# A change to a kernel

A Trainium2 kernel in Tile. Each change is traced through the code before it is run; then its result is given, and at the end why.

## The inputs

From the reference program:

~~~python
kernel_name = 'mk_prb_d1_jaxref_r2_013e1a'
_drawn_inputs = setup_inputs
def setup_inputs(seed: int=0):
    np.random.seed(seed)
    _w = jnp.asarray
    def _L0_attn_setup():
        import jax, jax.numpy as jnp
        import numpy as np
        H = 2048
        D = H // 4
        key = jax.random.key(seed)
        k1, k2, k3, k4, k5 = jax.random.split(key, 5)
        x = jax.random.normal(k1, (4, 2048, H), dtype=jnp.float32)
        s_in = 1.0 / np.sqrt(H)
        Wqkv = jax.random.normal(k2, (H, 3 * D), dtype=jnp.float32) * s_in
        bqkv = jax.random.normal(k3, (3 * D,), dtype=jnp.float32) * 0.01
        Wo = jax.random.normal(k4, (D, H), dtype=jnp.float32) * (1.0 / np.sqrt(D))
        bo = jax.random.normal(k5, (H,), dtype=jnp.float32) * 0.01
        return {'x': x, 'Wqkv': Wqkv, 'bqkv': bqkv, 'Wo': Wo, 'bo': bo}
    _L0_attn_in = _L0_attn_setup()
    def _L0_ffn_setup():
        import jax, jax.numpy as jnp
        import numpy as np
        IN_F = 2048
        OUT_F = 2048
        RANK = 8
        NUM_EXPERTS = 64
        TOP_K = 16
        ROUTER_DIM = 16
        ALPHA = 32
        SCALING = ALPHA / TOP_K
        BOTTLENECK = NUM_EXPERTS * RANK
        key = jax.random.key(seed)
        ks = jax.random.split(key, 5)
        x = jax.random.normal(ks[0], (4, 2048, IN_F), dtype=jnp.float32)
        bound_a = float(np.sqrt(6.0 / IN_F))
        A_w = jax.random.uniform(ks[1], (BOTTLENECK, IN_F), jnp.float32, -bound_a, bound_a)
        B_w = jax.random.normal(ks[2], (OUT_F, BOTTLENECK), dtype=jnp.float32) * 0.02
        Wq_w = jax.random.normal(ks[3], (ROUTER_DIM, IN_F), dtype=jnp.float32) * 0.02
        keys = jax.random.normal(ks[4], (NUM_EXPERTS, ROUTER_DIM), dtype=jnp.float32) * 0.01
        return {'x': x, 'A_w': A_w, 'B_w': B_w, 'Wq_w': Wq_w, 'keys': keys}
    _L0_ffn_in = _L0_ffn_setup()
    _d = {'L0_attn_x': _L0_attn_in['x'], 'L0_attn_Wqkv': _L0_attn_in['Wqkv'], 'L0_attn_bqkv': _L0_attn_in['bqkv'], 'L0_attn_Wo': _L0_attn_in['Wo'], 'L0_attn_bo': _L0_attn_in['bo'], 'L0_ffn_A_w': _L0_ffn_in['A_w'], 'L0_ffn_B_w': _L0_ffn_in['B_w'], 'L0_ffn_Wq_w': _L0_ffn_in['Wq_w'], 'L0_ffn_keys': _L0_ffn_in['keys']}
    _x0 = _d['L0_attn_x']
    _d['L0_attn_x'] = jax.random.normal(jax.random.fold_in(jax.random.key(seed), 1), (2, 2048, 2048), dtype=_x0.dtype)
    del _x0
    return _d
def setup_inputs(seed=0):
    import zlib
    import numpy as np
    out = dict(_drawn_inputs(seed))
    spreads = {}
    factors = {'L0_attn_bqkv': 5.802, 'L0_attn_bo': 5.737}
    for name, (base, spread) in spreads.items():
        noise = np.random.default_rng([zlib.crc32(name.encode()), seed]).standard_normal(out[name].shape)
        drawn = base * np.exp(spread * noise) if base else spread * noise
        out[name] = jnp.asarray(drawn.astype(out[name].dtype))
    for name, factor in factors.items():
        out[name] = (out[name] * factor).astype(out[name].dtype)
    return out
~~~

## The kernel

This version passes the check below. Parts that the changes do not touch are left out, as marked.

~~~python
from contextlib import ExitStack
import concourse.bass as bass
import concourse.tile as tile
from concourse import mybir
from concourse.masks import make_identity
from concourse._compat import with_exitstack
F32 = mybir.dt.float32
FR = mybir.dt.float32r
AF = mybir.ActivationFunctionType
ALU = mybir.AluOpType
AX = mybir.AxisListType
PSUM = bass.MemoryType.PSUM
DRAM = bass.MemoryType.DRAM
P = 128
C = 2048
NCH = C // P
D = 512
ND = D // P
NE = 64
RANK = 8
RD = 16
TOPK = 16
T = 512
NT = T // P
VH = (D + RD) // 2
EPS = 1e-5
SCALE = 1.0 / (512.0 ** 0.5)
LOW = -3.0e38
def raw(ap):
    return ap.bitcast(F32)
class Ring:
    def __init__(self, pool, *tags):
        self.pool, self.tags, self.n = pool, tags, 0
    def __call__(self, shape, dtype, name):
# ... lines 35 to 39 left out
        whole = self.pool.tile([shape[0], n], dtype, name=name, tag=t, bufs=1)
# ... lines 41 to 46 left out
PASSES = ((1, 0), (0, 1), (0, 0))
@with_exitstack
def attn_ffn_kernel(ctx: ExitStack, tc, x, xT, wq, wv, wob, bqk, bv, bo, keysT, out):
    nc = tc.nc
    NTOK = x.shape[0]
    SEQ = 2048
    NB = NTOK // T
    BPB = SEQ // T
    NK = SEQ // P
    HC = NCH // 2
    NFP = 6
    dram = ctx.enter_context(tc.tile_pool(name="scratch", bufs=1, space=DRAM))
    const = ctx.enter_context(tc.tile_pool(name="const", bufs=1))
    sb = ctx.enter_context(tc.tile_pool(name="sb", bufs=1))
    psum = ctx.enter_context(tc.tile_pool(name="psum", bufs=1, space=PSUM))
    def big(*js):
        return Ring(sb, *(f"B{j}" for j in js))
    def wide(*js):
        return Ring(sb, *(f"G{j}" for j in js))
    def half(*js):
        return Ring(sb, *(f"H{j}" for j in js))
    def mid(*js):
        return Ring(sb, *(f"h{j}" for j in js))
    order = [(f"B{j}", 1024) for j in range(37)] + [(f"G{j}", 17 * 64) for j in range(10)]
    order += [(f"h{j}", 9 * 64) for j in range(4)] + [(f"H{j}", 512) for j in range(9)]
    for tag, words in order:
        sb.tile([P, words], F32, name=f"slot{tag}", tag=tag, bufs=1)
    def acc():
        return psum.tile([P, T], F32, name="acc", tag="acc", bufs=7)
    def misc(shape=None):
        return psum.tile(shape or [P, T], F32, name="misc", tag="misc", bufs=1)
    ident = const.tile([P, P], F32, name="ident")
    make_identity(nc, ident)
    nhalf = const.tile([P, NT], F32, name="nhalf")
    nc.gpsimd.memset(nhalf, -0.5)
    last = {}
    def behind(*keys):
        ctx_ = ExitStack()
        for k in keys:
            ctx_.enter_context(tc.issue_after(last[k].ins))
        return ctx_
    def split_hi(hi, src):
        return nc.scalar.copy(hi, src)
    def split_lo(lo, src, hi, eng=None):
        return (eng or nc.vector).tensor_tensor(lo, src, raw(hi), ALU.subtract)
    def product(ps, st, mv, first, end):
        for n, (a_, b_) in enumerate(PASSES):
            last["pe"] = nc.tensor.matmul(
                ps, st(a_), mv(b_), start=first and n == 0, stop=end and n == 2
            )
    def scratch(name, n):
        return [dram.tile([P, 2, T], F32, name=f"{name}{j}") for j in range(n)]
    q_d, k_d = ([scratch(f"{c}_d{i}_", 2) for i in range(NB)] for c in "qk")
    qs_d = [scratch(f"qs_d{j}_", 4) for j in range(NB // 2)]
    kp_d = [
        [dram.tile([P, 2, n, 2, 2, P], F32, name=f"kp_d{kb}_{s}") for s, n in enumerate((2, 2, 2, 1))]
# ... lines 103 to 105 left out
    oz_d = [dram.tile([2, ND, P, T], F32, name=f"oz_d{i}") for i in range(NB)]
    sq_d = [[dram.tile([P, HC * P], F32, name=f"sq_d{k}_{fp}") for fp in range(NFP)] for k in range(4)]
    sv_d = [[dram.tile([P, HC // 2, VH], F32, name=f"sv_d{k}_{g}") for g in range(2)] for k in range(4)]
    tw_d = [[dram.tile([P, 2, 2, T], F32, name=f"tw_d{p}_{kk}") for kk in range(ND)] for p in range(2)]
    def oz_at(i, kind, c):
        return oz_d[i][c // 2, 2 * kind + c % 2]
    pending = []
    def store(dst, src):
        pending.append((dst, src))
    def flush():
        for dst, src in pending:
            last["store"] = nc.sync.dma_start(dst, src)
        pending.clear()
# ... lines 119 to 131 left out
    bv_sb = const.tile([P, ND], F32, name="bv_sb")
    kblk = const.tile([P, NT, NE], F32, name="kblk")
    bqk_sb = const.tile([P, 2 * ND], F32, name="bqk_sb")
    def constants():
        nc.sync.dma_start(bqk_sb, bqk)
        nc.sync.dma_start(bv_sb, bv)
        nc.gpsimd.memset(kblk, 0.0)
        for t in range(NT):
            nc.sync.dma_start(kblk[32 * t : 32 * t + RD, t, :], keysT)
    def rstd(dst, var, n):
        ve = const.tile([P, NT], F32, name="ve", bufs=2)
        nc.vector.tensor_scalar(ve[:, :n], var, EPS, None, ALU.add)
        nc.gpsimd.tensor_tensor(dst, ve[:, :n], nhalf[:, :n], ALU.pow)
    def row_stats(mv, xs, parts, st):
        for xt in xs:
            for h in range(xt.shape[1] // 512):
                nc.vector.bn_stats(st[:, parts, :], xt[:, h * 512 : (h + 1) * 512])
                parts += 1
        if parts == 4:
            nc.vector.bn_aggr(mv, st)
        return parts
    def stats_steps(i, r, cols, out):
        v, tiles = {}, {}
        per = C // cols
        def load(k):
            if k < NT * per:
                t, c = divmod(k, per)
                tiles[k] = r([P, cols], F32, "xs")
                r0 = i * T + t * P
                with behind("hi"):
                    nc.scalar.dma_start(tiles[k], x[r0 : r0 + P, c * cols : (c + 1) * cols])
        def rows(k):
            t, c = divmod(k, per)
            if k == 0:
                v["mv"] = const.tile([P, NT, 2], F32, name="mv", bufs=2)
                for n in range(len(r.tags) - 2):
                    load(n)
            if c == 0:
                v["st"] = const.tile([P, 4, 6], F32, name="st6", bufs=2)
                v["parts"] = 0
            load(k + len(r.tags) - 2)
            v["parts"] = row_stats(v["mv"][:, t, :], [tiles[k]], v["parts"], v["st"])
        def chain():
            mr = v["mr"] = const.tile([P, 2, NT], F32, name="mr", bufs=2)
            nc.vector.tensor_copy(mr[:, 0, :], v["mv"][:, :, 0])
            rstd(mr[:, 1, :], v["mv"][:, :, 1], NT)
        def spread_out():
            pt = misc([2 * NT, P])
            nc.tensor.transpose(pt, v["mr"].rearrange("p a t -> p (a t)"), ident)
            ts = const.tile([2 * NT, P], F32, name="ts", bufs=1)
            nc.scalar.copy(ts, pt)
            sd = dram.tile([2 * NT, P], F32, name=f"sd{i}")
# ... lines 184 to 192 left out
    def norm(i, mb):
        xn = []
        for c in range(NCH):
            xc = r_xc([P, T], F32, "xc")
            nc.sync.dma_start(xc, xT[c * P : (c + 1) * P, i * T : (i + 1) * T])
            nc.vector.tensor_tensor(xc, xc, mb[:, 0, :], ALU.subtract)
            nc.vector.tensor_tensor(xc, xc, mb[:, 1, :], ALU.mult)
            xh = r_xh([P, 2, T], FR, "xh")
            split_hi(xh[:, 0, :], xc)
            split_lo(xh[:, 1, :], xc, xh[:, 0, :])
            xn.append(xh)
        return xn
    def weights(src, shape, eng=None, queue=None, ring=None):
        ws = (ring or r_ws)([P, *shape], F32, "ws")
        issued = (queue or nc.sync).dma_start(ws, src)
        if queue is None:
            last["sp"] = issued
        wh = r_wh([P, 2, *shape], FR, "wh")
        last["hi"] = split_hi(wh[:, 0], ws)
        last["dve"] = split_lo(wh[:, 1], ws, wh[:, 0], eng)
        return wh
    def values_out(i, t, h, r, qr, ps, u=None):
        n0 = RD if h == 0 else 0
        at = 0 if h == 0 else VH - RD
        vs = r([P, 2, VH], FR, "vs")
        if u is None:
            v = ps
            if h == 0:
                nc.scalar.copy(qr[:, t, :RD], ps[:, :RD])
        else:
            v = raw(vs[:, 1, :])
            nc.vector.tensor_tensor(v[:, n0:], ps[:, n0:VH], u[:, n0:], ALU.add)
        last["ev"] = split_hi(vs[:, 0, n0:], v[:, n0:VH])
        split_lo(vs[:, 1, n0:], v[:, n0:VH], vs[:, 0, n0:])
        store(v_d[i][t][:, :, at : at + VH - n0], raw(vs[:, :, n0:]))
    def wv_piece(h, c2, eng=None, queue=None, ring=None):
        ch, cc = divmod(2 * c2, HC)
        return weights(wv[h, ch, :, cc : cc + 2, :], [2, VH], eng, queue, ring)
    def router_in():
        qr = const.tile([P, NT, 32], F32, name="qr", bufs=1)
        nc.gpsimd.memset(qr, 0.0)
        return qr
    def values(i, xn, steps):
        qr = router_in()
# ... lines 237 to 256 left out
    def first_block():
        xs0 = [r_xs, r_xs, r_xs] + [big(j) for j in range(16, 21)]
        xn = [r_xh([P, 2, T], FR, "xh") for c in range(NCH)]
        rows, mv = {}, const.tile([P, NT, 2], F32, name="mv", bufs=2)
        rs = const.tile([P, NT], F32, name="rs")
        nm = const.tile([P, NT], F32, name="nm")
        def load(t, cols):
            rows[t] = [xs0[2 * t + c]([P, 1024], F32, "xs") for c in range(2)]
            for c in range(2):
                for h in range(1024 // cols):
                    a = h * cols
                    (nc.scalar if t == 0 and c else nc.sync).dma_start(
                        rows[t][c][:, a : a + cols],
                        x[t * P : (t + 1) * P, c * 1024 + a : c * 1024 + a + cols],
                    )
        def normal(t):
            st = const.tile([P, 4, 6], F32, name="st6", bufs=2)
            row_stats(mv[:, t, :], rows[t], 0, st)
            last["nm"] = nc.vector.tensor_scalar(nm[:, t : t + 1], mv[:, t, 0:1], -1.0, None, ALU.mult)
            rstd(rs[:, t : t + 1], mv[:, t, 1:2], 1)
        def scale(t):
            for n in range(4):
                c, h = divmod(n, 2)
                v = rows[t][c][:, h * 512 : (h + 1) * 512]
                if n < 3:
                    last["row"] = nc.vector.tensor_scalar(
                        v, v, mv[:, t, 0:1], rs[:, t : t + 1], ALU.subtract, ALU.mult
                    )
                else:
                    nc.scalar.activation(v, v, AF.Identity, bias=nm[:, t : t + 1])
                    last["mul"] = nc.scalar.mul(v, v, rs[:, t : t + 1])
        def turn(t, g0=0, g1=NCH // 4):
            sl = slice(t * P, (t + 1) * P)
            for g in range(g0, g1):
                pt = acc()
                for j in range(4):
                    c = 4 * g + j
                    k = (c % 8) * P
                    nc.tensor.transpose(pt[:, j * P : (j + 1) * P], rows[t][c // 8][:, k : k + P], ident)
                for part in range(2):
                    for j in range(4):
                        hi, lo = (xn[4 * g + j][:, a, sl] for a in range(2))
                        pj = pt[:, j * P : (j + 1) * P]
                        if part == 0:
                            split_hi(hi, pj)
                        else:
                            last["row"] = split_lo(lo, pj, hi)
        r_w0 = Ring(sb, "h0", "h1", "h2", "h3", "B25", "B26", "B32", "B33")
        def mul(ps, wh, t, c2):
            sl = slice(t * P, (t + 1) * P)
            for cc in range(2):
                c = 2 * c2 + cc
                product(
                    ps[:, :VH], lambda a: xn[c][:, a, sl], lambda b: wh[:, b, cc, :],
                    c == 0, c == NCH - 1,
                )
# ... lines 313 to 322 left out
        def pieces(n):
            with behind("row", "nm", "mul"):
                while len(wh) < n:
                    eng = nc.gpsimd if 2 <= len(wh) < 5 else None
                    wh.append(wv_piece(0, len(wh), eng, ring=r_w0))
        pieces(1)
        turn(0, 0, 2)
        pieces(3)
        turn(0, 2, 4)
        pieces(5)
        load(1, 1024)
        ps = [acc() for t in range(NT)]
        for t in range(NT):
            if t + 1 < NT:
                with behind("row"):
                    normal(t + 1)
            if t == 0:
                pieces(6)
                load(2, 1024)
            for c2 in range(N2):
                if t + 1 < NT and c2 == 2:
# ... lines 344 to 348 left out
                if t + 1 < NT and c2 == 6:
                    with behind("pe"):
                        turn(t + 1)
                mul(ps[t], wh[c2], t, c2)
        qr = router_in()
        for t in range(NT):
            with behind("row"):
                values_out(0, t, 0, r_ev, qr, ps[t])
        flush()
        ps = [acc() for t in range(NT)]
        for c2 in range(N2):
            w = wv_piece(1, c2)
            for t in range(NT):
                mul(ps[t], w, t, c2)
        for t in range(NT):
            values_out(0, t, 1, r_ev, qr, ps[t])
        return xn, qr
    def router(qr):
        pt = misc([P, P])
        nc.tensor.transpose(pt, qr.rearrange("p t r -> p (t r)"), ident)
        qT = r_qT([P, P], F32, "qT")
        nc.scalar.copy(qT, pt)
        return qT
    def choose(qT):
# ... lines 373 to 377 left out
        sc = r_sc([P, NT, NE], F32, "sc")
        nc.scalar.copy(sc, psc)
        wk = r_wk([P, NT, NE], F32, "wk")
        m8 = const.tile([P, NT, 2, 8], F32, name="m8")
# ... lines 382 to 389 left out
        nc.scalar.activation(sc, sc, AF.Exp)
        nc.vector.scalar_tensor_tensor(wk, wk, LOW, sc, ALU.is_equal, ALU.mult)
        sm = const.tile([P, NT], F32, name="sm")
        nc.vector.tensor_reduce(sm, wk, AX.X, ALU.add)
        nc.vector.reciprocal(sm, sm)
        nc.vector.tensor_scalar(sm, sm, 2.0, None, ALU.mult)
        nc.vector.tensor_tensor(
            wk, wk, sm.unsqueeze(2).to_broadcast([P, NT, NE]), ALU.mult
        )
        return wk
    def gates(i, wk):
# ... lines 401 to 407 left out
        gd = dram.tile([NE, RANK, T], F32, name=f"gd{i}")
# ... lines 409 to 414 left out
    def gate(gf, n):
        g = r_g([P, T], F32, "g")
        nc.sync.dma_start(g, gf[n * P : (n + 1) * P, :])
        return g
    def feature_out(i, f, ps, gx, u=None):
        kind, n = divmod(f, ND)
        if kind < 2:
# ... lines 422 to 428 left out
        else:
# ... lines 430 to 435 left out
            store(oz_at(i, 0, n), zt)
    def ftile(i, f, xn, gx, then=None):
        ps = acc()
        kind, dc = divmod(f, ND)
# ... lines 440 to 459 left out
    def four_sums(w00, w01, w10, w11, dst):
        tt = nc.gpsimd.tensor_tensor
        tt(w11, w10, w11, ALU.add)
        tt(w10, w00, w10, ALU.subtract)
        tt(w00, w11, w00, ALU.subtract)
        tt(w01, w01, w00, ALU.subtract)
        with behind("store"):
            for k, w in enumerate((w11, w00, w10, w01)):
                nc.sync.dma_start(dst(k), w)
    def value_sums_in(m):
        w = {}
        for fh in range(2):
            for ch in range(2):
                w[fh, ch] = r_ws([P, 2, VH], F32, "ws")
                nc.sync.dma_start(w[fh, ch], wv[fh, ch, :, 2 * m : 2 * m + 2, :])
        return w
    def value_sums(m, w):
        four_sums(
            w[0, 0], w[0, 1], w[1, 0], w[1, 1],
            lambda k: sv_d[k][m // 2][:, 2 * (m % 2) : 2 * (m % 2) + 2, :],
        )
    PHASES = ("P1", "P2", "P6", "P5", "P3", "P7", "P4")
    WHERE = {"P1": (0, 0), "P2": (0, 1), "P4": (1, 1), "P5": 0, "P6": 1, "P7": 2, "P3": 3}
    GROUPS = ((10, 11, 12, 13), (16, 17, 18, 19), (20, 21, 0, 1), (2, 3, 4, 5))
    T_SLOTS = (14, 15, 30, 31, 22, 23, 24, 36, 34, 35, 32, 33)
    PAIRS = range(1, NB // 2)
    NCP = HC // 2
    xg, tsp, gfs, stat_steps = {}, {}, {}, {}
    ITEMS = {
# ... lines 489 to 516 left out
        def load(cp):
            t = big(group[cp])([P, 2, T], F32, "xq")
            c0 = (ch * HC + 2 * cp) * P
            i = 2 * j + a
            nc.sync.dma_start(
                t, xT[c0 : c0 + 2 * P, i * T : (i + 1) * T].rearrange("(k p) t -> p k t", p=P)
            )
            xg[j, ch, a, cp] = t
        def norm(cp):
            t, mb = xg[j, ch, a, cp], mbs[2 * j + a]
            nc.vector.tensor_tensor(t, t, mb[:, 0:1, :].to_broadcast([P, 2, T]), ALU.subtract)
            nc.vector.tensor_tensor(t, t, mb[:, 1:2, :].to_broadcast([P, 2, T]), ALU.mult)
# ... lines 529 to 532 left out
    def split_steps(j, ph, ch, a):
        def one(cp):
            t = xg[j, ch, a, cp]
            hi, lo = (r_t([P, 2, T], FR, "t") for k in range(2))
            split_hi(hi, t)
            split_lo(lo, t, hi)
            tsp[j, ph, cp] = hi, lo
        return [lambda cp=cp: one(cp) for cp in range(NCP)]
    def sum_steps(j, eng, to, x0, x1, op):
        def one(cp):
            eng.tensor_tensor(xg[(j, *to, cp)], xg[(j, *x0, cp)], xg[(j, *x1, cp)], op)
        return [lambda cp=cp: one(cp) for cp in range(NCP)]
    def mixed(*lists):
        n = max(map(len, lists))
        return [
            st for k in range(n) for ls in lists
            for st in ls[k * len(ls) // n : (k + 1) * len(ls) // n]
        ]
# ... lines 551 to 601 left out
                x_steps(j + 1, *b00)[1][2:], split_steps(j + 1, "P1", *b00)[:2],
            ) + mixed(split_steps(j + 1, "P1", *b00)[2:], x_steps(j + 1, *b10)[1][2:])
# ... lines 604 to 611 left out
    XU, YU, XV, YV = {}, {}, {}, {}
    def phase_out(j, ph, it, ps, qr, gx):
        i0, i1 = 2 * j, 2 * j + 1
        if it == "V":
            t_of = [(t, p[:, :VH]) for t, p in enumerate(ps)]
            X_, Y_ = XV, YV
# ... lines 618 to 632 left out
        def result(i, h, n, p, u):
            if it == "V":
                values_out(i, n, h, r_vs, qr, p, u)
            else:
                feature_out(i, ND * (n // 2) + 2 * h + n % 2, p, gx, u)
# ... lines 638 to 661 left out
        ops = [tsp[j, ph, cp] for cp in range(NCP)]
        qr, gx = None, {}
# ... lines 664 to 709 left out
    QO = ("P1", "P7", "P2", "P6", "P4", "P5", "P3")
    NPAIR = NB // 2
    NKS = NK // 2
# ... lines 713 to 721 left out
    MADE = ("P1", "P2", "P4", "P5", "P7", "P6", "P3")
    def key_steps(kb, d):
        v = {}
        def load():
            for h in range(2):
                v[h] = ks["R"]([P, T], F32, "kr")
                nc.sync.dma_start(v[h], k_d[kb][h][:, d, :])
        def quad(a, h):
            return v[h].rearrange("p (m a k) -> p a m k", m=2, a=2)[:, a]
        outs = []
        def out(n=2):
            for k in range(min(n, len(outs))):
                nc.sync.dma_start(*outs.pop(0))
# ... lines 735 to 762 left out
    KEYS = {}
    def key_list(a, b, more=True):
        for k in range(a, b + 1):
            if k not in KEYS:
                KEYS[k] = key_steps(k // 2, k % 2)
        steps = [KEYS[a][0]] if a == 0 else []
        for k in range(a, b):
            ops = list(KEYS[k][1])
            if k + 1 < b or more:
                ops.insert(3, KEYS[k + 1][0])
            steps += ops
        return steps
    def query_steps(j, ring, ds=(0, 1)):
# ... lines 776 to 778 left out
            def load():
                for h in range(2):
                    for t in range(2):
                        v[h, t] = ring([P, T], F32, "qs")
                        nc.sync.dma_start(v[h, t], q_d[2 * j + t][h][:, d, :])
            def sums():
                tt(v[1, 1], v[1, 1], v[0, 1], ALU.subtract)
                tt(v[0, 1], v[0, 1], v[0, 0], ALU.subtract)
                tt(v[0, 0], v[1, 1], v[0, 0], ALU.add)
                tt(v[1, 0], v[1, 0], v[0, 0], ALU.subtract)
            def out():
                for k, at in enumerate(((0, 1), (0, 0), (1, 1), (1, 0))):
                    nc.sync.dma_start(qs_d[j][k][:, d, :], v[at])
            return [load, sums, out]
        return [st for d in ds for st in steps(d)]
    def query_load(j, n, ring=None):
        step = QO[n]
        h, t = {"P1": (0, 0), "P2": (1, 0), "P3": (1, 1)}.get(step, (0, 0))
        src = q_d[2 * j + t][h]
        if step in ("P4", "P5", "P6", "P7"):
# ... lines 799 to 806 left out
    def query_split(j, n):
        hl, at = qop[j, QO[n]]
        hi, lo = hl or [r_qt([P, 2, T], FR, "qt") for k in range(2)]
        split_hi(hi, at)
        split_lo(lo, at, hi)
        qop[j, QO[n]] = hi, lo
    def key_load(i):
        if 2 * i >= NPAIR * NKS * 7:
            return
        t = r_kt([P, 2, 2, 2, P], FR, "kt")
        for o in range(2):
            k, step = seq[2 * i + o]
            j, m = divmod(k, NKS)
            kb = j // 2 * BPB + m // 2
            n = MADE.index(step)
            last["sp"] = nc.sync.dma_start(raw(t[:, o]), kp_d[kb][n // 2][:, :, n % 2, m % 2])
            kop[2 * i + o] = t[:, o]
    xn, qr = first_block()
    tile_of = lambda fp, fh: ND * (fp // 2) + 2 * fh + fp % 2
    for i in range(2):
# ... lines 827 to 829 left out
        nxt, gx, held, vsum = None, {}, {}, None
# ... lines 831 to 845 left out
        for k, (fp, fh, summed) in enumerate(order):
# ... lines 847 to 867 left out
            if k >= 8 and i:
                split_steps(1, "P1", 0, 0)[k - 8]()
            if fh == 1 and summed:
                flat = lambda w: w.rearrange("p k f -> p (k f)")
                four_sums(*(flat(w) for w in held[0] + held[1]), lambda n: sq_d[n][fp])
            if fh == 1 and vsum:
                value_sums(*vsum)
                vsum = None
        xn = nxt
    r_ph = wide(0, 1, 2, 3, 4, 5)
# ... lines 878 to 880 left out
    r_xv = wide(6)
    r_yv = mid(2, 3)
    r_vs = mid(0, 1)
    r_ev = big(27, 28, 29, 9)
    fetch(0)
# ... lines 886 to 897 left out
    flush()
    free = [f"B{j}" for j in (*T_SLOTS[3:], 27, 28, 29, 9, 6, 7, 8)] + ["G7", "G8", "G6"]
    r_M = half(0, 1)
    r_mt = half(2)
    r_mq = half(3)
    r_mbc = half(4, 5)
    r_L = half(6)
    r_rl = half(7)
    r_ot = half(8)
    r_oo = mid(0, 1, 2)
    r_ll = mid(3)
    r_tp = mid(0, 1, 2, 3)
    r_ph = wide(0, 1, 2)
    r_vt = wide(3, 4, 5, 9)
    ks = {"R": mid(0, 1, 2, 3), "st": wide(0, 1, 2), "n": 2}
    S, tag_of, mbc, pt_, M, L, av, rl_, vt_, lsum = {}, {}, {}, {}, {}, {}, {}, {}, {}, {}
    ones = mid(2)([P, P], F32, "ones")
    nc.vector.memset(ones, 1.0)
    onesr = const.tile([P, P], FR, name="onesr")
    nc.scalar.copy(onesr, ones)
    NQ = T // 32
    mr32 = const.tile([P, 32], F32, name="mr32")
    with behind("dve"):
        nc.vector.memset(mr32, 0.0)
    mrT = const.tile([P, 32], F32, name="mrT")
    mhl = const.tile([32 + NQ, 32], FR, name="mhl")
    with behind("dve"):
        nc.vector.memset(raw(mhl), 0.0)
    pick = const.tile([32 + NQ, NQ], F32, name="pick")
    with behind("dve"):
        nc.vector.tensor_tensor(
            pick, ident[: 32 + NQ, :NQ], ident[: 32 + NQ, 32 : 32 + NQ], ALU.add
        )
    def unit(blk, m):
        t = free.pop(0)
        tag_of[blk, m] = t
        S[blk, m] = Ring(sb, t)([P, 2, T], F32, "sp")
        return S[blk, m]
    def greatest(blk, m, a):
        u = S[blk, m]
        if m:
            nc.vector.tensor_tensor(M[blk], M[blk], u[:, a, :], ALU.max)
        elif blk in M:
            M[blk] = r_M([P, T], F32, "M")
            nc.vector.tensor_tensor(M[blk], u[:, 0, :], u[:, 1, :], ALU.max)
        else:
            M[blk] = None
    bank, later = {}, []
    def seed(k):
        b = bank["U"] = acc()
        if k < 3:
            nc.tensor.matmul(b, bank["k"], bank["q"], start=True, stop=True)
        nc.scalar.copy(b, bank["P1"])
    def score(g):
        k, step = seq[g]
        j, m = divmod(k, NKS)
        b0, b1 = 2 * j, 2 * j + 1
        more = step not in ("P1", "P7")
        if step == "P6":
            bank["U0"] = bank["U"]
        name = {"P2": "P1", "P4": "P7", "P6": "U0", "P5": "U0", "P3": "U0"}.get(step, step)
        if not more:
            bank[step] = acc()
        ps = bank[name]
        st, mv = kop.pop(g), qop[j, step]
        for d in range(2):
            for i, (a, c) in enumerate(PASSES):
                last["pe"] = nc.tensor.matmul(
                    ps, st[:, d, a, :], mv[c][:, d, :],
                    start=not more and d == 0 and i == 0, stop=d == 1 and i == 2,
                    skip_group_check=more,
                )
        tt, copy = nc.vector.tensor_tensor, nc.scalar.copy
        if later:
            greatest(*later.pop())
        if step == "P1":
            bank["k"], bank["q"] = st[:, 0, 0, :], mv[0][:, 0, :]
            if k < NKS:
                seed(k)
        elif step == "P7":
            copy(unit(b1, m)[:, 1, :], ps)
        elif step == "P2":
            copy(unit(b0, m)[:, 0, :], ps)
            later.append((b0, m, 0))
        elif step == "P6":
            copy(S[b0, m][:, 1, :], ps)
        elif step == "P4":
            tt(S[b0, m][:, 1, :], S[b0, m][:, 1, :], ps, ALU.add)
            greatest(b0, m, 1)
        elif step == "P5":
            tt(S[b1, m][:, 1, :], S[b1, m][:, 1, :], ps, ALU.add)
            greatest(b1, m, 1)
        elif step == "P3":
            copy(S[b1, m][:, 0, :], ps)
            later.append((b1, m, 0))
            if NKS <= k + 1 < NPAIR * NKS:
                seed(k + 1)
    def maxes(blk):
        mt = r_mt([P, T], F32, "mt")
        nc.vector.transpose(mt, M[blk])
        nc.vector.tensor_reduce(
            mr32[:, :NQ], mt.rearrange("p (a i) -> p a i", i=32), AX.X, ALU.max
        )
        nc.vector.transpose(mrT, mr32)
        m16 = const.tile([NQ, 32], F32, name="m16", bufs=2)
        nc.vector.tensor_tensor(m16, mrT[:NQ], mrT[32 : 32 + NQ], ALU.max)
        nc.vector.tensor_tensor(m16, m16, mrT[64 : 64 + NQ], ALU.max)
        nc.vector.tensor_tensor(m16, m16, mrT[96 : 96 + NQ], ALU.max)
        nc.vector.tensor_copy(mhl[:NQ], m16)
        nc.vector.tensor_tensor(mhl[32 : 32 + NQ], m16, raw(mhl[:NQ]), ALU.subtract)
        mq = r_mq([32 + NQ, NQ, 32], FR, "mq")
        last["mq"] = nc.vector.tensor_tensor(
            mq,
            raw(mhl).unsqueeze(1).to_broadcast([32 + NQ, NQ, 32]),
            pick.unsqueeze(2).to_broadcast([32 + NQ, NQ, 32]),
            ALU.mult,
        )
        M[blk] = mq
    def spread(blk):
        pm = misc()
        nc.tensor.matmul(
            pm, onesr[: 32 + NQ], M[blk].rearrange("p a i -> p (a i)"), start=True, stop=True
        )
        mbc[blk] = r_mbc([P, T], F32, "mbc")
        nc.scalar.copy(mbc[blk], pm)
    blocks = range(NB)
    def soft(c):
        if c >= NB * NK:
            return
        blk, k = blocks[c // NK], c % NK
        u = S[blk, k // 2]
        if k % 2 == 0:
            nc.vector.tensor_tensor(
                u, u, mbc[blk].unsqueeze(1).to_broadcast([P, 2, T]), ALU.subtract
            )
            nc.scalar.activation(u, u, AF.Exp, scale=SCALE)
        e = u[:, k % 2, :]
        ph = r_ph([P, 2, T], FR, "ph")
        split_hi(ph[:, 0, :], e)
        split_lo(ph[:, 1, :], e, ph[:, 0, :])
        pt_[c] = ph
        if k == 1:
            L[blk] = r_L([P, T], F32, "L")
            nc.vector.tensor_tensor(L[blk], u[:, 0, :], e, ALU.add)
        elif k > 1:
            nc.vector.tensor_tensor(L[blk], L[blk], e, ALU.add)
        if k % 2:
            free.append(tag_of[blk, k // 2])
        if k == NK - 1:
            lh, ll = r_ot([P, T], FR, "ls"), r_ll([P, T], FR, "ls")
            split_hi(lh, L[blk])
            split_lo(ll, L[blk], lh)
            lsum[blk] = lh, ll
    def load_v(c):
        if c >= NB * NK:
            return
        blk, k = blocks[c // NK], c % NK
        vt = vt_[c] = r_vt([P, 2, D], FR, "vt")
        last["sp"] = nc.sync.dma_start(raw(vt), v_d[blk // BPB * BPB + k // NT][k % NT])
    def weigh(n):
        c, d = divmod(n, ND)
        blk, k = blocks[c // NK], c % NK
        if d == 0:
            load_v(c + 3)
            soft(c + 2)
        if k == 0:
            av[blk, d] = acc()
        vt, ph = vt_[c], pt_[c]
        product(
            av[blk, d], lambda a: vt[:, a, d * P : (d + 1) * P], lambda b: ph[:, b, :],
            k == 0, k == NK - 1,
        )
        if k == NK - 2 and d == 2:
            lh, ll = lsum[blk]
            with behind("pe"):
                pl = misc()
                nc.tensor.matmul(pl, onesr, ll, start=True, stop=False)
                nc.tensor.matmul(pl, onesr, lh, start=False, stop=True)
            rl_[blk] = r_rl([P, T], F32, "rl")
            nc.vector.reciprocal(rl_[blk], pl)
        if k == NK - 1 and d == ND - 1:
            for d in range(ND):
                ot = r_oo([P, T], F32, "ot")
                nc.vector.tensor_tensor(ot, av[blk, d], rl_[blk], ALU.mult)
                nc.scalar.activation(ot, ot, AF.Identity, bias=bv_sb[:, d : d + 1])
                nc.sync.dma_start(oz_at(blk, 1, d), ot)
    STEPS = ("P1", "P2", "P6", "P5", "P3", "P7", "P4")
    TH = 256
    NH = T // TH
    NA = TH // P
    tw, S_, U, xo, bo_bc = {}, {}, {}, {}, {}
    X = {}
    def combos(p, kk):
        v = {}
        tt = nc.vector.tensor_tensor
        def load():
            for h in range(2):
                for c in range(2):
                    v[h, c] = r_tp([P, T], F32, "tp")
                    nc.sync.dma_start(v[h, c], wob[:, h * ND + kk, 2 * p + c, :])
        def sums():
            tt(v[0, 0], v[0, 1], v[0, 0], ALU.subtract)
            tt(v[0, 1], v[1, 1], v[0, 1], ALU.subtract)
            tt(v[1, 1], v[1, 1], v[0, 0], ALU.subtract)
            tt(v[1, 0], v[1, 1], v[1, 0], ALU.subtract)
        def out():
            for at, (a, b) in zip(((0, 0), (1, 1), (1, 0), (0, 1)), ((0, 0), (0, 1), (1, 0), (1, 1))):
                nc.sync.dma_start(tw_d[p][kk][:, a, b, :], v[at])
        return [load, sums, out]
    def moving(p, step, kk):
        small = p == 1 and (2 * STEPS.index(step) + kk // 2) % 4 > 1
        def load():
            n = 2 * p
            if small:
                ws = tw[p, step, kk] = [r_wo1([P, T], F32, "wo") for k in range(2)]
            else:
                ws = tw[p, step, kk] = r_wo([P, 2, T], F32, "wo")
                ws = [ws[:, k, :] for k in range(2)] if step not in ("P1", "P2", "P3") else ws
            if step in ("P1", "P2", "P3"):
                k0, c = {"P1": (kk, n), "P2": (ND + kk, n), "P3": (ND + kk, n + 1)}[step]
                if small:
                    for k in range(2):
                        nc.sync.dma_start(ws[k], wob[:, k0 + k, c, :])
                else:
                    nc.sync.dma_start(ws, wob[:, k0 : k0 + 2, c, :])
            else:
                a, b = {"P5": (0, 0), "P6": (0, 1), "P4": (1, 0), "P7": (1, 1)}[step]
                for k in range(2):
                    nc.sync.dma_start(ws[k], tw_d[p][kk + k][:, a, b, :])
        def split():
            ws = tw[p, step, kk]
            hi, lo = (r_tm[STEPS.index(step)]([P, 2, T], FR, "wb") for k in range(2))
            if small:
                for k in range(2):
                    split_hi(hi[:, k, :], ws[k])
                    split_lo(lo[:, k, :], ws[k], hi[:, k, :])
            else:
                split_hi(hi, ws)
                split_lo(lo, ws, hi)
            for k in range(2):
                tw[p, step, kk + k] = hi[:, k, :], lo[:, k, :]
        return load, split
    def load_x(g):
        j, h = divmod(g, NH)
        for a, b in ((0, 0), (0, 1), (1, 0), (1, 1)):
            t = r_x([P, ND, TH], F32, "xz")
            nc.sync.dma_start(
                t, oz_d[2 * j + a][b, :, :, h * TH : (h + 1) * TH].rearrange("k p t -> p k t")
            )
            X[g, a, b] = t
    def sums(q, step):
        g = q % (NB // 2 * NH)
        x = {(a, b): X[g, a, b] for a in range(2) for b in range(2)}
        if step == "P2":
            X[g, "S1"] = r_x([P, ND, TH], F32, "xz")
            nc.vector.tensor_tensor(X[g, "S1"], x[1, 0], x[1, 1], ALU.add)
        if step == "P6":
            nc.vector.tensor_tensor(x[1, 0], x[0, 0], x[1, 0], ALU.subtract)
            nc.vector.tensor_tensor(x[0, 0], X[g, "S1"], x[0, 0], ALU.subtract)
        if step == "P3":
            nc.vector.tensor_tensor(x[0, 1], x[0, 1], x[0, 0], ALU.subtract)
    def split(q, step):
        g = q % (NB // 2 * NH)
        src = {
            "P1": (0, 0), "P2": (0, 1), "P6": (0, 0), "P3": (0, 1), "P7": (1, 0), "P4": (1, 1),
        }.get(step)
        src = X[(g, *src)] if src else X[g, "S1"]
        hi, lo = (r_s([P, ND, TH], FR, "s") for a in range(2))
        split_hi(hi, src)
        split_lo(lo, src, hi)
        S_[q, step] = (hi, lo)
    def load_bo(p):
        t = r_bo([P, 2, T], F32, "bo_bc")
        nc.sync.dma_start(
            t.rearrange("p a t -> p (a t)"), bo[:, 2 * p * T : (2 * p + 2) * T].to_broadcast([P, 2 * T])
        )
        for c in range(2):
            bo_bc[p, c] = t[:, c, :]
    def rows(q, t, a):
        j, h = divmod(q % (NB // 2 * NH), NH)
        r0 = (2 * j + a) * T + h * TH + t * P
        return slice(r0, r0 + P)
    def cols(q, c):
        n = 2 * (q // (NB // 2 * NH)) + c
        return slice(n * T, (n + 1) * T)
    def residual(q, t, a, c):
        xs = r_xo([P, T], F32, "xo")
        nc.sync.dma_start(xs, x[rows(q, t, a), cols(q, c)])
        nc.gpsimd.tensor_tensor(xs, xs, bo_bc[q // (NB // 2 * NH), c], ALU.add)
        xo[q, t, a, c] = xs
    def finish(q, t, a, c, ps, op=ALU.add):
        xs = xo[q, t, a, c]
        nc.vector.tensor_tensor(xs, xs, ps, op)
        nc.sync.dma_start(out[rows(q, t, a), cols(q, c)], xs)
    def multiply(q, step, t, ps=None):
        p = q // (NB // 2 * NH)
        sl = slice(t * P, (t + 1) * P)
        more = ps is not None
        ps = ps if more else acc()
# ... lines 1197 to 1205 left out
    def combine(q, step, t, ps):
# ... lines 1207 to 1213 left out
        if step == "P2":
            finish(q, t, 0, 0, ps)
        elif step == "P6":
            nc.vector.tensor_tensor(u, u, ps, ALU.add)
        elif step == "P5":
            if t == 0:
                uv[1] = r_u([P, NA, T], F32, "u")
            v = uv[1][:, t, :]
            nc.vector.tensor_tensor(v, u, ps, ALU.add)
            for a in range(2):
                nc.gpsimd.tensor_tensor(xo[q, t, a, 1], xo[q, t, a, 1], v, ALU.add)
        elif step == "P3":
            finish(q, t, 0, 1, ps)
        elif step == "P7":
            nc.vector.tensor_tensor(u, u, ps, ALU.add)
            nc.gpsimd.tensor_tensor(xo[q, t, 1, 0], xo[q, t, 1, 0], u, ALU.add)
            finish(q, t, 1, 1, ps)
        elif step == "P4":
            finish(q, t, 1, 0, ps, ALU.subtract)
    NG = NB // 2 * NH
    uv = {}
    jobs = [(q, step) for q in range(2 * NG) for step in STEPS]
    def ahead(n):
        if n >= len(jobs):
            return
        q, step = jobs[n]
        if step == "P1":
            load_x(q % NG)
        sums(q, step)
        if step != "P6" or q == 0:
            if step == "P5" and q:
                split(q, "P6")
            split(q, step)
    NG1 = NKS * 7
    NW = 2 * NK * ND
    total = NPAIR * NG1
    begin = [NG1 * (j + 1) + (9 if j in (0, NPAIR - 1) else 5) for j in range(NPAIR)]
    side = {}
    def deal(g, steps, every=1):
        for k, st in enumerate(steps):
            side.setdefault(g + k * every, []).append(st)
    def keys(k, g, load):
        first, steps = key_steps(k // 2, k % 2)
        deal(load, [first])
        deal(g, steps)
    def spaced(g, steps):
        for k, st in enumerate(steps):
            deal(g + (0, 3, 4)[k % 3] + 5 * (k // 3), [st])
    for n in range(3):
        keys(8 + n, 5 + 14 * n, 14 * n)
    def small_ring():
        ks.update(R=mid(0, 1), st=mid(2, 3), n=1)
    r_qs = wide(3, 4, 5, 9)
    for g, st in zip((2, 6, 8, 12, 16, 18), query_steps(1, r_qs)):
        deal(g, [st])
    deal(NG1 + 2, [small_ring])
    for n, g in (
        (11, NG1 + 6), (12, NG1 + 18), (13, NG1 + 48), (14, 2 * NG1 + 9), (15, 2 * NG1 + 19)
    ):
        keys(n, g, g - 2)
    spaced(NG1 + 36, query_steps(2, r_tp))
    spaced(2 * NG1 + 35, query_steps(3, r_tp))
    slots = [2 * NG1 + 45, 2 * NG1 + 50] + [3 * NG1 + k for k in (7, 12, 17, 22, 38, 43)]
    for k, g in enumerate(slots):
        spaced(g, combos(k // ND, k % ND))
    for j in range(1, NPAIR):
        loads, splits = (
            [lambda j=j, n=n, f=f: f(j, n) for n in range(7)] for f in (query_load, query_split)
        )
        for n in range(7):
            g = NG1 * j - (14, 7, 5, 4, 3, 2, 1)[n]
            if j > 1:
                deal(g, [loads[n], splits[n]], (5, 3)[n > 0])
            else:
                g = (44, 49, 51, 52, 53, 54, 55)[n]
                if n < 4:
                    deal(30 + 4 * n, [lambda n=n: query_load(1, n, r_qs)])
                else:
                    deal(g, [loads[n]])
                deal(g if n < 4 else g + 4, [splits[n]])
    deal(begin[0] - 8, [lambda c=c: load_v(c) for c in range(3)])
    deal(begin[0] - 3, [lambda c=c: soft(c) for c in range(2)])
    done = 0
    for g in range(begin[-1]):
        if g < total:
            score(g)
            if g % 2:
                key_load(g // 2 + 4)
        j, n = divmod(g, NG1)
        for st in side.get(g, []):
            with behind("sp"):
                st()
        if j and j <= NPAIR:
            if n == 2:
                maxes(2 * j - 1)
            if n in (1, 4):
                with behind("pe"):
                    spread(2 * j - 2 + n // 4)
        if n == NG1 - 2 and j < NPAIR:
            maxes(2 * j)
        for i in range(NPAIR - 1):
            if begin[i] <= g < begin[i + 1]:
                to = NW * i + NW * (g + 1 - begin[i]) // (begin[i + 1] - begin[i])
                while done < to:
                    weigh(done)
                    done += 1
    kt_, qt_ = list(r_kt.tags), list(r_qt.tags)
    a_, b_ = ([tag_of[blk, m] for m in range(NKS)] for blk in blocks[-2:])
    sp_ = [t for t in free if t not in a_]
    ph_, vt2_ = list(r_ph.tags), list(r_vt.tags)
    assert len(sp_) == 3
    def slots_of(*tags):
        return Ring(sb, *tags)
    r_wo = slots_of(*kt_[:2])
    r_wo1 = mid(0, 1, 2, 3)
    r_x = slots_of(*a_[:6])
    r_s = slots_of(*kt_[2:], *sp_[:2], a_[6])
    r_u = slots_of(a_[7], *b_[:2])
    r_bo = slots_of(sp_[2], vt2_[3])
    slots = [*qt_, *b_[2:], *ph_, *vt2_[:3]]
    r_tm = [slots_of(*slots[4 * n : 4 * n + 4]) for n in range(len(STEPS))]
    r_xo = half(0, 1, 2, 3, 4, 5, 6, 7)
    half_of = {}
    while done < NW * NPAIR:
        weigh(done)
        done += 1
        c, d = divmod(done - NW * (NPAIR - 1), ND)
        if d == 0 and 1 <= c <= 18:
            k, part = (c - 1) // 2, (c - 1) % 2
            if part == 0:
                if k < 8:
                    half_of[k] = moving(0, STEPS[k // 2], 2 * (k % 2))
                    with behind("sp"):
                        half_of[k][0]()
            elif k:
# ... lines 1349 to 1359 left out
        bank = {}
        for n, step in enumerate(STEPS):
# ... lines 1362 to 1384 left out
def kernel(**inputs):
# ... lines 1386 to 1416 left out
    args = [nc.dram_tensor(k, v.shape, mybir.dt.from_np(v.dtype), kind="ExternalInput").ap() for k, v in data.items()]
    args.append(nc.dram_tensor("out_y", (ntok, C), F32, kind="ExternalOutput").ap())
# ... lines 1419 to 1423 left out
~~~

## The check

Each version is built for the chip and then run in the instruction-level simulator with its race detector on. The run must end, and the outputs must be finite and agree with the reference within bounds. A version can fail by a data race, a semaphore race, a deadlock, NaN or inf, wrong values, a read of memory that it has not written, or a refusal by the build. The simulator fills memory that was never written with NaN and refuses most reads of bytes that still belong to an earlier tile. Tile gives a tile its slot at its first write; tiles of one tag take their slots in the order in which the code first writes them, while other ready work may be reordered; a deadlock over slots is found when the kernel is built. The race detector takes semaphore waits and drains, with what follows from them, as order. Queue order serves between TensorE's matmuls and transposes, except in the row-tile case below; on another engine it does not order a compute instruction's write after an earlier compute instruction's read, whatever the distance. It also counts as data races, when nothing orders them, two engines on one PSUM bank and 32-partition quadrant, reads included; two matmuls from different row tiles of one tiling mode into one bank and quadrant; and two Pool instructions in which different Q7 cores both read or both write the same 16 partitions, the cores being counted from each operand's start partition. A wait on an engine's compute instruction covers its earlier compute instructions. Most reads of SBUF or PSUM bytes last written under another tensor's name are refused, padding included.

## Change 1, to the kernel above

~~~diff
--- before.py
+++ after.py
@@ -71,8 +71,12 @@
     order += [(f"h{j}", 9 * 64) for j in range(4)] + [(f"H{j}", 512) for j in range(9)]
     for tag, words in order:
         sb.tile([P, words], F32, name=f"slot{tag}", tag=tag, bufs=1)
-    def acc():
-        return psum.tile([P, T], F32, name="acc", tag="acc", bufs=7)
+    banks = list(range(7))
+    def acc(n=None):
+        if n is None:
+            n = banks.pop(0)
+            banks.append(n)
+        return psum.tile([P, T], F32, name="acc", tag=f"acc{n}", bufs=1)
     def misc(shape=None):
         return psum.tile(shape or [P, T], F32, name="misc", tag="misc", bufs=1)
     ident = const.tile([P, P], F32, name="ident")
@@ -904,7 +908,8 @@
     r_L = half(6)
     r_rl = half(7)
     r_ot = half(8)
-    r_oo = mid(0, 1, 2)
+    r_oo = mid(0, 1, 2, 3)
+    ot_ = {}
     r_ll = mid(3)
     r_tp = mid(0, 1, 2, 3)
     r_ph = wide(0, 1, 2)
@@ -944,10 +949,10 @@
             M[blk] = None
     bank, later = {}, []
     def seed(k):
-        b = bank["U"] = acc()
-        if k < 3:
+        b = bank["U"] = acc(5 - 4 * (k < NKS and k % 2))
+        if k < 2:
             nc.tensor.matmul(b, bank["k"], bank["q"], start=True, stop=True)
-        nc.scalar.copy(b, bank["P1"])
+        last["copy"] = nc.scalar.copy(b, bank["P1"])
     def score(g):
         k, step = seq[g]
         j, m = divmod(k, NKS)
@@ -957,7 +962,7 @@
             bank["U0"] = bank["U"]
         name = {"P2": "P1", "P4": "P7", "P6": "U0", "P5": "U0", "P3": "U0"}.get(step, step)
         if not more:
-            bank[step] = acc()
+            bank[step] = acc((4 if step == "P1" else 6) - 4 * (k < NKS and k % 2))
         ps = bank[name]
         st, mv = kop.pop(g), qop[j, step]
         for d in range(2):
@@ -967,7 +972,10 @@
                     start=not more and d == 0 and i == 0, stop=d == 1 and i == 2,
                     skip_group_check=more,
                 )
-        tt, copy = nc.vector.tensor_tensor, nc.scalar.copy
+        def tt(*ops):
+            last["add"] = nc.vector.tensor_tensor(*ops)
+        def copy(*ops):
+            last["copy"] = nc.scalar.copy(*ops)
         if later:
             greatest(*later.pop())
         if step == "P1":
@@ -1021,16 +1029,23 @@
         mbc[blk] = r_mbc([P, T], F32, "mbc")
         nc.scalar.copy(mbc[blk], pm)
     blocks = range(NB)
-    def soft(c):
+    def soft(c, part=None):
         if c >= NB * NK:
+            return
+        if part is None:
+            for part in range(3):
+                soft(c, part)
             return
         blk, k = blocks[c // NK], c % NK
         u = S[blk, k // 2]
-        if k % 2 == 0:
+        if part == 0 and k % 2 == 0:
             nc.vector.tensor_tensor(
                 u, u, mbc[blk].unsqueeze(1).to_broadcast([P, 2, T]), ALU.subtract
             )
+        if part == 1 and k % 2 == 0:
             nc.scalar.activation(u, u, AF.Exp, scale=SCALE)
+        if part < 2:
+            return
         e = u[:, k % 2, :]
         ph = r_ph([P, 2, T], FR, "ph")
         split_hi(ph[:, 0, :], e)
@@ -1059,15 +1074,16 @@
         blk, k = blocks[c // NK], c % NK
         if d == 0:
             load_v(c + 3)
-            soft(c + 2)
+        if d < 3:
+            soft(c + 2, d)
         if k == 0:
-            av[blk, d] = acc()
+            av[blk, d] = acc(d)
         vt, ph = vt_[c], pt_[c]
         product(
             av[blk, d], lambda a: vt[:, a, d * P : (d + 1) * P], lambda b: ph[:, b, :],
             k == 0, k == NK - 1,
         )
-        if k == NK - 2 and d == 2:
+        if k == NK - 1 and d == 1:
             lh, ll = lsum[blk]
             with behind("pe"):
                 pl = misc()
@@ -1075,12 +1091,15 @@
                 nc.tensor.matmul(pl, onesr, lh, start=False, stop=True)
             rl_[blk] = r_rl([P, T], F32, "rl")
             nc.vector.reciprocal(rl_[blk], pl)
-        if k == NK - 1 and d == ND - 1:
-            for d in range(ND):
-                ot = r_oo([P, T], F32, "ot")
-                nc.vector.tensor_tensor(ot, av[blk, d], rl_[blk], ALU.mult)
-                nc.scalar.activation(ot, ot, AF.Identity, bias=bv_sb[:, d : d + 1])
-                nc.sync.dma_start(oz_at(blk, 1, d), ot)
+        if k == NK - 1:
+            ot = ot_[blk, d] = r_oo([P, T], F32, "ot")
+            nc.scalar.copy(ot, av[blk, d])
+            if d == ND - 1:
+                for d in range(ND):
+                    ot = ot_[blk, d]
+                    nc.vector.tensor_tensor(ot, ot, rl_[blk], ALU.mult)
+                    nc.scalar.activation(ot, ot, AF.Identity, bias=bv_sb[:, d : d + 1])
+                    nc.sync.dma_start(oz_at(blk, 1, d), ot)
     STEPS = ("P1", "P2", "P6", "P5", "P3", "P7", "P4")
     TH = 256
     NH = T // TH
@@ -1247,7 +1266,7 @@
     NG1 = NKS * 7
     NW = 2 * NK * ND
     total = NPAIR * NG1
-    begin = [NG1 * (j + 1) + (9 if j in (0, NPAIR - 1) else 5) for j in range(NPAIR)]
+    begin = [NG1 * (j + 1) + (9 if j in (0, NPAIR - 1) else 6) for j in range(NPAIR)]
     side = {}
     def deal(g, steps, every=1):
         for k, st in enumerate(steps):
@@ -1294,6 +1313,7 @@
     deal(begin[0] - 8, [lambda c=c: load_v(c) for c in range(3)])
     deal(begin[0] - 3, [lambda c=c: soft(c) for c in range(2)])
     done = 0
+    last["add"] = last["dve"]
     for g in range(begin[-1]):
         if g < total:
             score(g)
@@ -1301,12 +1321,12 @@
                 key_load(g // 2 + 4)
         j, n = divmod(g, NG1)
         for st in side.get(g, []):
-            with behind("sp"):
+            with behind("sp", "copy", "add"):
                 st()
         if j and j <= NPAIR:
             if n == 2:
                 maxes(2 * j - 1)
-            if n in (1, 4):
+            if n in (2, 4):
                 with behind("pe"):
                     spread(2 * j - 2 + n // 4)
         if n == NG1 - 2 and j < NPAIR:
~~~

### Trace

1. The diff, hunk by hunk.
 - `acc`: one tag `acc` with `bufs=7` becomes seven tags `acc0`..`acc6` with `bufs=1`. With no argument, a rotation over `banks` picks the tag.
 - `r_oo`: mid(0..3) instead of three; new dict `ot_`.
 - `seed`: tag `5 - 4*(k < NKS and k % 2)`; first matmul for `k < 2`; records `last["copy"]`.
 - `score`: tags for P1 (4 or 0) and P7 (6 or 2); wrappers record `last["add"]` and `last["copy"]`.
 - `soft`: three parts.
 - `weigh`: parts spread over d = 0..2, `acc(d)`, row-sum matmuls moved to the last chunk, ScalarE evacuation into `ot`.
 - `begin` middle entries move 5 to 6; `last["add"]` gets an initial value; side steps go behind three keys; first `spread` moves from n = 1 to n = 2.

2. PSUM space. Seven tags of one [128, 512] fp32 tile take seven 2 KiB banks, and `misc` takes one. Total is 8 of 8 banks, as before. Space closes.

3. Meaning of the new `acc()`. Before, a new tile could take any free slot of seven. Now the tile is bound at the call to one tag, hence one bank, and its first write needs that tag's previous tile released. Question: is any accumulator held while seven further `acc()` calls go by?

4. Calls in `first_block`. If the rotation starts at s, `turn(0, 0, 2)` takes s, s+1 and `turn(0, 2, 4)` takes s+2, s+3. Then `ps = [acc() for t in range(NT)]` makes four calls. Name the tag of ps[0] p: ps[0..3] have p, p+1, p+2, p+3 (mod 7). With s = 0 they are 4, 5, 6, 0. Unseen lines before this only shift s, not these differences.

5. Trip t = 0. `mul(ps[0], wh[c2], 0, c2)` first writes ps[0] at c2 = 0, so ps[0] owns tag p. At c2 == 6, `turn(t + 1)` runs `for g in range(g0, g1)` with g1 = NCH // 4 = 4, each with `pt = acc()`. The four calls take p+4, p+5, p+6, p+7, and p+7 is p modulo 7. So pt of turn(1), g = 3, has ps[0]'s tag. Lines 344 to 348 are left out; an additional `acc()` there would only make an earlier g meet tag p.

6. When is ps[0] released? Its remaining accessors are `mul` at c2 = 6 and 7, and the reads in `values_out(0, 0, 0, r_ev, qr, ps[0])`. The muls need only xn columns of t = 0 and later weights, so Tile may schedule them past the blocked transposes. `values_out` is written after the whole t loop. Could it be pulled forward as ready work?

7. Its ScalarE reads could: `nc.scalar.copy(qr...)` and `split_hi` carry no VectorE ordering. But `split_lo(vs[:, 1, n0:], v[:, n0:VH], ...)` is a VectorE instruction reading ps[0], traced inside `with behind("row")`. That adds an edge to `last["row"].ins` on that engine. By then `last["row"]` was last set by `split_lo` in `turn(3)`, g = 3, because at t = 3 no further turn runs (`t + 1 < NT` is false). So ps[0]'s final read is ordered after the last split of turn(3).

8. Does that last split need the blocked pt? Continue the rotation with no extra calls. turn(2) takes p+8..p+11, which is p+1, p+2, p+3, p+4. turn(3) takes p+5, p+6, p, p+1. The g = 3 tile of turn(3) has tag p+1. Earlier holders of p+1, by first write, are ps[1] at t = 1, c2 = 0, then turn(2) g = 0 at c2 = 6. turn(2) g = 0 needs ps[1] released, and ps[1]'s `split_lo` also lies in the `behind("row")` block. That is already one loop: turn(3) g = 3 waits for turn(2) g = 0, which waits for ps[1], which waits for the split of turn(3) g = 3.

9. A second loop goes through tag p. turn(1) g = 3 fills xn chunks 12..15 for t = 1, which ps[1] needs at c2 = 6, 7. It waits for ps[0]'s release, which step 7 puts behind turn(3). Tag p is also used by turn(3) g = 2, which follows turn(1) g = 3. Reordering ready work does not help, because every edge is a slot release, a data dependency or the explicit issue edge. If hidden lines add calls, ps[0] is still met within turn(1), and turn(1) still feeds ps[1]. The old version avoids this: with ps[0] live, six slots circulate freely, and at t = 2 with three sums live four remain for turn(3).

10. Score banks, for completeness. k = 0 uses 4, 5, 6; k = 1 uses 0, 1, 2; k = 7 uses 0, 1, 2; k >= 8 always 4, 5, 6. `weigh` uses 0..3 from g = 65, after k = 7. Did dropping the seed matmul at k = 2 lose written bits? Bank 5 got a full 512-column start matmul at k = 0, bank 1 at k = 1, and only accumulating full matmuls follow. ScalarE writes do not change the bits, as the Trainium skill's PSUM page states, so later seeds are added to. This closes.

11. Row sums. `lsum` is made by part 2 of chunk NK-1, at c = NK-3, d = 2; its use at k = NK-1, d = 1 is later. `rl_` is written there before d = 3 reads it. Four `ot` tiles live at once match four `r_oo` tags; `ls` on h3 is read by the matmul before `ot` number four takes h3 at d = 3. Legal ScalarE copies from PSUM to SBUF. `last["copy"]` exists after score(0)'s seed. Closes.

12. Weighing. The later hunks look consistent, but the default rotation binds turn tiles to banks still held by `ps`, and their release is tied behind later turns. This is certain on every schedule and met in the first block, when slots are assigned during the build. The forecast is a deadlock over PSUM slots.

Verdict before the run: it deadlocks (chance of passing: 5 in 100).

### Result

The version deadlocked.

~~~text
DeadlockException: Deadlock detected!
Tile qr_2220 (needed by I-2221, InstMemset from kernel.py::237) is waiting for a slot of tag 'qr' (without tag= or offset=, a tile's tag is its name) of pool 'const' (bufs=1); all of that tag's slots are held by qr_873.
Tile acc_570 (needed by I-571, InstMatmult from kernel.py::299) is waiting for a slot of tag 'acc4' of pool 'psum' (bufs=1); all of that tag's slots are held by acc_446.
Tile wh_901 (needed by I-902, InstTensorCopy from kernel.py::93) is waiting for a slot of tag 'G0' of pool 'sb' (bufs=1); all of that tag's slots are held by wh_367.
Tile ws_1015 (needed by I-1016, InstDMACopy from kernel.py::211) is waiting for a slot of tag 'h0' of pool 'sb' (bufs=1); all of that tag's slots are held by ws_899.
Tile ws_1044 (needed by I-1045, InstDMACopy from kernel.py::211) is waiting for a slot of tag 'h1' of pool 'sb' (bufs=1); all of that tag's slots are held by ws_928.
Tile ws_1073 (needed by I-1074, InstDMACopy from kernel.py::211) is waiting for a slot of tag 'h2' of pool 'sb' (bufs=1); all of that tag's slots are held by ws_957.
Tile ws_1102 (needed by I-1103, InstDMACopy from kernel.py::211) is waiting for a slot of tag 'h3' of pool 'sb' (bufs=1); all of that tag's slots are held by ws_986.
Tile wh_930 (needed by I-931, InstTensorCopy from kernel.py::93) is waiting for a slot of tag 'G1' of pool 'sb' (bufs=1); all of that tag's slots are held by wh_398.
Tile wh_959 (needed by I-960, InstTensorCopy from kernel.py::93) is waiting for a slot of tag 'G2' of pool 'sb' (bufs=1); all of that tag's slots are held by wh_403.
Tile wh_988 (needed by I-989, InstTensorCopy from kernel.py::93) is waiting for a slot of tag 'G3' of pool 'sb' (bufs=1); all of that tag's slots are held by wh_434.
Tile wu_1438 (needed by I-1439, InstDMACopy from kernel.py::448) is waiting for a slot of tag 'B34' of pool 'sb' (bufs=1); all of that tag's slots are held by wu_1144.
[cut]
~~~

## Trying a fix

Steps 5 to 9 found it. With s = 0, p is 4: acc_570, asked for at tag 'acc4', fits turn(1), g = 3, and the holder acc_446 fits ps[0]. With `values_out` left behind the last split of turn(3), a repair must keep turn tiles off banks of sums already begun. The message is cut.

~~~diff
--- before.py
+++ after.py
@@ -293,5 +293,5 @@
             sl = slice(t * P, (t + 1) * P)
             for g in range(g0, g1):
-                pt = acc()
+                pt = acc(3 + g)
                 for j in range(4):
                     c = 4 * g + j
@@ -336,5 +336,5 @@
         pieces(5)
         load(1, 1024)
-        ps = [acc() for t in range(NT)]
+        ps = [acc(t) for t in range(NT)]
         for t in range(NT):
             if t + 1 < NT:
~~~

The sums take acc0 to acc3 and the transposes acc3 to acc6. Only acc3 is shared, and turn(3) fills and reads it before ps[3] is first written, so no turn waits for a later evacuation. The total stays eight banks. The risk is a hidden acc() call in the left-out phases that holds a sum over seven calls, or a fault in the scoring or weighing hunks that this deadlock hid. Chance of passing: 76 in 100.

The patched version passed the check.

The run confirms that fixed banks for the first block's sums and turn tiles remove the deadlock; the patched version was not run on a chip. The patch cures the fault and gives up only the rotation there; every other hunk stays, though none was tested alone. If the left-out `seq` ends in P3, the printed code never pops the last `later` entry, before the change too, so the last block's maximum can miss scores; short of overflow, that does not change the exact value of the softmax.

## Why change 1 failed

Rule, from the message and the check's text: a tag with `bufs=1` gives its next tile no slot until the holder's last access. The rotating `acc()` fixes the tag at the call, so a bank that is free under another tag cannot serve a waiting tile.

The same lines passed with one tag of seven buffers, because any free slot served a turn tile: three sums live at t = 2 left four.

On a chip. The build stops while the instructions are being ordered, so no program exists and nothing reaches a chip.

The trace in hindsight. The forecast was right. Steps 5 and 7 decided it, and steps 8 and 9 close the loops.

Steps 5 and 9 allowed for calls in left-out lines; the reported tag agrees with no such shift. Step 11 takes `score(0)` to be P1, though `seq` is not printed. The build stopped before any simulation, so the failure tests nothing in steps 10 and 11. The patched version keeps the score banks and row-sum lines examined there, and it passed.

To carry over. When one multi-buffer PSUM tag becomes a rotation over single-buffer tags, number every call through the loops and check that no later tile lands on the tag of a long-lived accumulator whose last read is ordered, by data or by an issue-order edge such as `behind(...)`, after that later tile's work.
